# A change to a kernel

A Trainium2 kernel in raw Bass. Each change is traced through the code before it is run; then its result is given, and at the end why.

## The inputs

From the reference program:

~~~python
kernel_name = 'mk_cond_seq_d4_seqx_r8_6bc75e'
~~~

The reference program's inputs, by name, type and shape:

~~~text
x: float32 [16, 128, 128]
cond_1024: float32 [16, 128]
mask_BxSxSx11_ik0: int32 [16, 128, 128, 11]
mask_Bx1xSxS_ff0: float32 [16, 1, 128, 128]
L0_cond_ln_g: float32 [128]
L0_cond_ln_b: float32 [128]
L0_cond_Wg: float32 [128, 128]
L0_cond_bg: float32 [128]
L0_cond_Wb: float32 [128, 128]
L0_cond_bb: float32 [128]
L0_cond_Wqkv: float32 [384, 128]
L0_cond_bqkv: float32 [384]
L0_cond_Wp: float32 [128, 128]
L0_cond_bp: float32 [128]
L0_cond_W1: float32 [512, 128]
L0_cond_b1: float32 [512]
L0_cond_W2: float32 [128, 512]
L0_cond_b2: float32 [128]
L1_cond_W_self: float32 [128, 256]
L1_cond_b_self: float32 [128]
L1_cond_w_bias: float32 [11]
L1_cond_b_bias: float32 []
L1_cond_Wq: float32 [2, 128, 128]
L1_cond_bq: float32 [2, 128]
L1_cond_Wk: float32 [2, 128, 128]
L1_cond_bk: float32 [2, 128]
L1_cond_Wout: float32 [2, 16, 8, 128]
L1_cond_bout: float32 [2, 128]
L2_cond_ln_w: float32 [128]
L2_cond_ln_b: float32 [128]
L2_cond_cond_w: float32 [128, 256]
L2_cond_cond_b: float32 [256]
L2_cond_proj_in_w: float32 [128, 4096]
L2_cond_attn_proj_w: float32 [1024, 128]
L2_cond_attn_proj_b: float32 [128]
L2_cond_ff_proj_w: float32 [512, 128]
L2_cond_ff_proj_b: float32 [128]
L3_cond_w_proj: float32 [256, 128]
L3_cond_b_proj: float32 [256]
L3_cond_rms_weight: float32 [128]
~~~

## The kernel

This version passes the check below. Parts that the changes do not touch are left out, as marked.

~~~python
from contextlib import ExitStack
import concourse.bass as bass
from concourse import mybir
F32 = mybir.dt.float32
F32R = mybir.dt.float32r
BF16 = mybir.dt.bfloat16
I32 = mybir.dt.int32
ALU = mybir.AluOpType
ACT = mybir.ActivationFunctionType
AX = mybir.AxisListType.X
NB, S, D = 16, 128, 128
# ... lines 12 to 18 stand in the diff
NG, NL = 20, 11
HC = 6
NC1 = 3
H1P = HC * NC1
GM = 4
# ... lines 24 to 27 left out
EPS = 1e-5
NEG = -9000000000000000.0
BIG_ROUND = 12582912.0
# ... lines 31 to 41 left out
BC_COLS, BC_N = columns(("bv0", D), ("bp0", D), ("b_self", D), ("bout", 2 * D), ("attn_b", D), ("ff_b", D),
                        ("w_bias", NL), ("b_bias", 1))
COL_COLS, COL_N = columns(("bq1", 2), ("bk1", 2), ("part_q", 1), ("part_k", 1))
CST_COLS, CST_N = columns(("ident", P), ("bd_k", H0 * NG), ("bd_v", NC1 * HC * HD0), ("cos", ROT), ("sin", ROT), ("sel4", NC0), ("sel8", H2 // 2))
def need(engine, sem, value):
    if isinstance(value, int) and value <= 0:
        return
    engine.wait_ge(sem, value)
def slots(engine, slot, first, last, total):
    for t in range(first):
        slot(t, t % 2)
    with engine.Fori(first // 2, last // 2) as i:
        for u in range(2):
            slot(2 * i + u, u)
    for t in range(last, total):
        slot(t, t % 2)
def one(b):
    return slice(b, b + 1) if isinstance(b, int) else bass.ds(b, 1)
def live(b):
    return not isinstance(b, int) or 0 <= b < NB
def build(nc, x, cond_t, cond_r, w0, bias_qk0, w1, wc, rows, bc, cols, cst_d, adj, w2, attn_w, ff_w, mask, mask_t, out,
          upto=3, dump=None):
    ctx = ExitStack()
    with ctx:
        def sb(name, shape, dt=F32, where=ctx):
            return where.enter_context(nc.sbuf_tensor(name, shape, dt))
        def sem(name):
            return ctx.enter_context(nc.semaphore(name))
        bank = [ctx.enter_context(nc.psum_tensor(f"bank{i}", [P, 512], F32)) for i in range(8)]
        X = sb("X", [P, NB, D])
        bc_sb = sb("bc_sb", [P, BC_N])
        cols_sb = sb("cols_sb", [P, COL_N])
        cst_sb = sb("cst_sb", [P, CST_N])
        carrier = sb("carrier", [P, 1])
        identB = sb("identB", [P, P], BF16)
        sel0 = sb("sel0", [P, NC0, P], BF16)
        eps_c = sb("eps_c", [P, 1])
        neg_half = sb("neg_half", [P, NB])
        AB0T = sb("AB0T", [P, 2, NB])
        AB2T = sb("AB2T", [P, 2, NB])
# ... lines 82 to 90 left out
        def cst(name):
            a, b = CST_COLS[name]
            return cst_sb[:, a:b]
        ident = cst("ident")
# ... lines 95 to 102 left out
        sel12 = sb("sel12", [3 * NC0, NC0, S], BF16, l0)
        mean0 = sb("mean0", [P, NB, 2], F32, l0)
        rstd0 = sb("rstd0", [P, NB], F32, l0)
# ... lines 106 to 140 left out
        cabs = sb("cabs", [NB, D], F32, raw)
        wabs = sb("wabs", [P, 2 * D], F32, raw)
        onesP = sb("onesP", [P, P], F32, raw)
        sb2 = sb("sb2", [NB, 2 * D], F32, raw)
        R2 = sb("R2", [NB, 2 * D], F32, raw)
        R3 = sb("R3", [NB, 2 * D], F32, raw)
        emb3 = sb("emb3", [NB, 2 * D], F32, raw)
        cq = sb("cq", [NB, D], F32, raw)
        cq_s = sb("cq_s", [NB, 3], F32, raw)
        wq = sb("wq", [P, 2 * D], F32, raw)
        wq_s = sb("wq_s", [P, 3], F32, raw)
        cqT = sb("cqT", [P, NB], F32, raw)
        condT = sb("condT", [P, NB], F32, raw)
        condR = sb("condR", [NB, D], F32, raw)
# ... lines 155 to 158 left out
        st_all = sb("st_all", [P, NB, 6], F32, raw)
        raw.close()
        Bc = sb("Bc", [P, NB, 2, NG], F32, l1)
        xs = sb("xs", [P, D], F32, l1)
# ... lines 163 to 173 left out
        VW = sb("VW", [HC * NG, 2, 2, H1P, HD0 + 1], F32, l1)
        aff = sb("aff", [P, 2, H0 * NG], F32, l1)
        mx1 = sb("mx1", [P, 2, H0], F32, l1)
        ex1 = sb("ex1", [P, 2, H1P * NG], F32, l1)
        exT = sb("exT", [HC * NG, 2, NC1 * S], F32, l1)
# ... lines 179 to 225 left out
        scr3 = nc.dram_tensor("scr3", (NB, 2 * D), F32, kind="Internal").ap()
# ... lines 227 to 230 left out
        def row(name):
            a, b = ROW_COLS[name]
            return rows_sb[:, a:b]
        def w0c(name):
            a, b = W0_COLS[name]
            return w0_sb[:, a:b]
        def wcc(name):
# ... lines 238 to 247 stand in the diff
        d_out = sem("d_out")
        s_qp, s_qpr, d_scr1, d_qp = sem("s_qp"), sem("s_qpr"), sem("d_scr1"), sem("d_qp")
        d_adj = sem("d_adj")
        d_w2, d_wo, d_mask, d_scr3, d_ab3 = sem("d_w2"), sem("d_wo"), sem("d_mask"), sem("d_scr3"), sem("d_ab3")
        s_act = sem("s_act")
        s_q = sem("s_q")
        s_p = sem("s_p")
        s_cqT, s_R2, s_R2T, s_R3 = sem("s_cqT"), sem("s_R2"), sem("s_R2T"), sem("s_R3")
# ... lines 256 to 273 left out
        a_at = sem("a_at")
# ... lines 275 to 278 left out
        a_h1 = sem("a_h1")
# ... lines 280 to 292 left out
        b_xs = sem("b_xs")
        b_rs = sem("b_rs")
        b_nz = sem("b_nz")
        b_cp = sem("b_cp")
        b_xT = sem("b_xT")
# ... lines 298 to 301 left out
        b_sTs = sem("b_sTs")
# ... lines 303 to 312 left out
        b_ex = sem("b_ex")
        b_eT = sem("b_eT")
        b_eTs = sem("b_eTs")
        b_PV = sem("b_PV")
# ... lines 317 to 367 left out
        def _(sp):
            sp.dma_start(condT[:, :], cond_t).then_inc(d_cond, 16)
# ... lines 370 to 383 stand in the diff
            sp.wait_ge(s_R0, 3)
            sp.dma_start(scr0, R0[:, :]).then_inc(d_scr0, 16)
            sp.wait_ge(d_scr0, 16)
            sp.dma_start(AB0[:, :, :], scr0.rearrange("(o b) d -> o b d", o=1).to_broadcast([P, NB, 2 * D]))\
                .then_inc(d_ab0, 16)
            sp.dma_start(w1_sb[:, :], w1).then_inc(d_w1, 16)
# ... lines 390 to 398 left out
            sp.dma_start(QP1[:, :, :], scr1.rearrange("(o b) d -> o b d", o=1).to_broadcast([P, NB, D]))\
                .then_inc(d_qp, 16)
            if upto == 0:
# ... lines 402 to 415 stand in the diff
                    .then_inc(d_ab3, 16)
                sp.dma_start(maskN[:, :, :], mask.rearrange("b q k -> q b k")).then_inc(d_mask, 16)
                sp.dma_start(maskT[:, :, :], mask_t.rearrange("b k q -> k b q")).then_inc(d_mask, 16)
                sp.wait_ge(c_out, 1)
                if upto == 2:
                    sp.wait_ge(c_out, NB)
                    sp.dma_start(out.rearrange("b t d -> t b d"), X[:, :, :]).then_inc(d_out, 16)
                    sp.wait_ge(d_out, 16)
                else:
                    with sp.Fori(0, NB) as b:
                        sp.wait_ge(c_out, b + 1)
                        sp.dma_start(out[bass.ds(b, 1), :, :].rearrange("b t d -> t b d"), X[:, bass.ds(b, 1), :])\
                            .then_inc(d_out, 16)
                    sp.wait_ge(d_out, 16 * NB)
            if upto == 1:
                sp.wait_ge(b_x2, NB)
                sp.dma_start(out.rearrange("b t d -> t b d"), X[:, :, :]).then_inc(d_out, 16)
                sp.wait_ge(d_out, 16)
        @block.tensor
        def _(pe):
            def busy(n, into):
                for _ in range(n):
                    pe.matmul(into[:, :], identB[:, :], sel0[:, :, :].rearrange("p c s -> p (c s)"), start=True,
                              stop=True)
            pe.wait_ge(d_cond, 64)
            pe.matmul(bank[7][0:NB, 0:2 * D], condT[:, :], wcc("gb"), start=True, stop=True).then_inc(s_gb0, 1)
            pe.matmul(bank[5][0:NB, 0:D], condT[:, :], wcc("self_q"), start=True, stop=True).then_inc(s_qp, 1)
# ... lines 443 to 457 stand in the diff
            def l0_slot(t, u):
                g, f, e = t, t - 1, t - 2
                front, att, end = live(g), live(f), live(e)
# ... lines 461 to 463 left out
                def scores(r):
# ... lines 465 to 470 left out
                    for c in range(NC0):
                        w = wide(c)
                        last = pe.matmul(bank[3 + r % 3][:, c * S:w * S], pack[rows_r, v, 0, c, :],
# ... lines 474 to 476 left out
                def scores_t(r):
# ... lines 478 to 482 left out
                    for c in range(NC0):
# ... lines 484 to 486 left out
                        last = pe.matmul(dst[:, c * S:(c + 1) * S], sel0[32 * r:32 * r + 8, c, :], mT0[32 * r:32 * r + 8, :],
                                         start=False, stop=True)
                    last.then_inc(a_ST, 1)
                def values(r):
# ... lines 491 to 494 left out
                    for c in range(NC0):
                        n = G * r + c
                        w = min(n + 4, H0)
                        last = pe.matmul(bank[6][:, n * VW0:w * VW0], P0[:, r % 2, c * S:(c + 1) * S],
# ... lines 499 to 504 left out
                def project(n, c):
                    last = pe.matmul(bank[1 + n][:, c * S:(c + 1) * S], w0c("qk"[n])[:, c * P:(c + 1) * P],
# ... lines 507 to 527 left out
                if end:
                    if isinstance(e, int) and e == 0:
                        pe.wait_ge(d_w1, 16)
# ... lines 531 to 536 left out
                    for c in range(NC0):
                        project(0, c)
                if front:
                    need(pe, a_pack, 2 * g)
                    busy(BUSY, bank[2])
                if att:
                    need(pe, a_nm, 2 * f + 2)
                    need(pe, a_V, min(g + 1, NB) if isinstance(g, int) else g + 1)
                    pe.matmul(bank[7][:, 128:256], nm0[:, :], identB[:, :], start=True, stop=True)\
                        .then_inc(a_mT, 1)
# ... lines 547 to 549 left out
                if att:
# ... lines 551 to 553 left out
                if att:
# ... lines 555 to 557 left out
                if att:
                    values(0)
                if front:
                    project(1, 3)
# ... lines 562 to 584 stand in the diff
            pe.wait_ge(g_bc, 4)
            for n in range(NB // GM):
                last = pe.transpose(bank[1][:, n * GM * NG:(n + 1) * GM * NG],
                                    vb1[:, GM * n:GM * (n + 1), :].rearrange("p a c -> p (a c)"),
                                    ident[0:GM * NG, 0:GM * NG])
# ... lines 590 to 595 stand in the diff
                def weighted(d):
                    need(pe, b_eTs, 2 * e + 1 + d)
                    if d == 0:
                        need(pe, b_VW, e + 1)
# ... lines 600 to 614 stand in the diff
                        need(pe, b_kbd, 2 * a + 1 + d)
# ... lines 616 to 621 stand in the diff
                    for d in range(2):
                        pe.matmul(bank[1][:, 256 + NG * d:256 + NG * (d + 1)], w1c("k")[:, d * D:(d + 1) * D],
                                  selfT[:, v, 0:NG], start=True, stop=True)
                    for d in range(2):
                        last = pe.matmul(bank[1][:, d * S:(d + 1) * S], w1c("q")[:, d * D:(d + 1) * D],
# ... lines 627 to 648 stand in the diff
                              w1c("out"), start=True, stop=True).then_inc(b_kv, 1)
            slots(pe, l1_slot, 4, NB, NB + 3)
# ... lines 651 to 655 left out
            def l2_slot(t, u):
                g, f, a = t, t - 1, t - 2
                lead, front, att = live(g), live(f), live(a)
                v = 1 - u
                def project(j):
# ... lines 661 to 672 left out
                    if j < 6:
# ... lines 674 to 677 left out
                        last = pe.matmul(dst[:, :], uTl[:, v, :], w2h[:, cs], start=False, stop=True)
                    else:
                        c0 = FF if j == 6 else 0
                        for c in range(FF // P):
                            last = pe.matmul(dst[:, c * S:(c + 1) * S], w_ff[:, c0 + c * P:c0 + (c + 1) * P],
                                             uT2[:, v, :], start=True, stop=True)
                    last.then_inc(c_pj, 1)
                def turn(j):
# ... lines 686 to 690 left out
                    for c in range(4):
                        last = pe.transpose(bank[3][:, c * S:(c + 1) * S], qkt[:, j % 2, c * P:(c + 1) * P], ident)
                    last.then_inc(c_T, 1)
                def rough(r):
# ... lines 695 to 699 left out
                    for c in range(4):
                        last = pe.matmul(bank[7][:, c * S:(c + 1) * S], qkB[h0:h0 + 64, 0, c0 + c, :],
                                         qkB[h0:h0 + 64, 1, c0 + c, :], start=True, stop=True)
                    last.then_inc(c_G, 1)
                def scores_t(r):
# ... lines 705 to 710 left out
                    for c in range(4):
# ... lines 712 to 714 left out
                        last = pe.matmul(dst, sel2[h0:h0 + 24, c0 + c, :], mT2[h0:h0 + 24, :],
                                         start=False, stop=True)
                    last.then_inc(c_ST, 1)
                def values(r):
# ... lines 719 to 723 left out
                    for c in range(4):
                        last = pe.matmul(bank[6][:, c * (HD2 + 1):(c + 1) * (HD2 + 1)],
# ... lines 726 to 792 left out
                if att:
# ... lines 794 to 797 left out
                    for c in range(FF // P):
                        last = pe.matmul(bank[0][:, 384:512], ffT[:, u, c, :], w_fo[:, c, :], start=False,
# ... lines 800 to 807 left out
            slots(pe, l2_slot, 4, NB, NB + 2)
        @block.vector
        def _(dve):
            dve.wait_ge(s_gb0, 1)
            dve.wait_ge(d_cond, 64)
            dve.tensor_tensor(gb0[:, :], bank[7][0:NB, 0:2 * D], row("gb0"), ALU.add).then_inc(s_R0, 1)
            dve.wait_ge(s_R0, 1)
            dve.tensor_tensor(R0[:, D:2 * D], gb0[:, 0:D], row("ln_b0"), ALU.mult).then_inc(s_R0, 1)
            dve.tensor_tensor(R0[:, 0:D], gb0[:, 0:D], row("ln_g0"), ALU.mult)
            dve.wait_ge(s_R0, 2)
# ... lines 818 to 830 stand in the diff
                dve.tensor_copy(bqk_part[:, n, :], rest).then_inc(s_bq, 1)
                if n < 2:
                    dve.wait_ge(s_bq, 2 * n + 1)
# ... lines 834 to 839 stand in the diff
                instruction.then_inc(s_q, 1)
# ... lines 841 to 852 stand in the diff
                def maxima(r):
# ... lines 854 to 856 left out
                    dve.tensor_reduce(m0[:, r, :], bank[3 + r % 3][:, :].rearrange("p (c k) -> p c k", c=NC0),
                                      AX, ALU.max).then_inc(a_max, 1)
                def packed(n):
                    need(dve, a_rnd, 2 * g + 1 + n)
                    need(dve, a_ST, NC0 * (g - 1))
                    dve.tensor_tensor(pack[:, u, n, :, :].rearrange("p c s -> p (c s)"), bank[1 + n][:, :],
                                      rnd[:, n, :], ALU.subtract).then_inc(a_pack, 1)
# ... lines 864 to 901 left out
                if live(e):
                    need(dve, a_h1, e + 1)
                    dve.bn_stats(st0[:, :], h1[:, u, :]).then_inc(a_bn, 1)
                if live(e):
# ... lines 906 to 908 left out
                    dve.bn_aggr(mv0[:, u, :], st0[:, :]).then_inc(a_bn, 1)
                if live(e):
                    for n, (flt, lab, cnt, vb) in enumerate(((labF0, lab0, cnt0, vb0), (labF1, lab1, cnt1, vb1))):
                        need(dve, g_flt, 2 * e + 1 + n)
                        dve.tensor_reduce(cnt[:, e, :], flt[:, :].rearrange("p (m l) -> p m l", l=NL),
                                          AX, ALU.add).then_inc(g_cnt, 1)
                        need(dve, g_lab, 2 * e + 1 + n)
# ... lines 916 to 924 stand in the diff
                    dve.reciprocal(rc0[:, :], O[:, :, HD0]).then_inc(a_rc, 1)
                    need(dve, a_rc, f + 1)
                    need(dve, a_atT, f)
                    dve.scalar_tensor_tensor(out=at0[:, :].rearrange("p (h d) -> p h d", h=H0), in0=O[:, :, 0:HD0],
# ... lines 929 to 974 stand in the diff
            dve.wait_ge(g_cnt, 2 * NB)
            dve.wait_ge(g_vb, 2 * NB)
            for cnt, vb in ((cnt0, vb0), (cnt1, vb1)):
                dve.tensor_scalar(cnt[:, :, :], cnt[:, :, :], 0.0, NEG, ALU.is_le, ALU.mult).then_inc(g_bc, 1)
# ... lines 979 to 988 left out
            dve.wait_ge(g_bc, 6)
# ... lines 990 to 995 stand in the diff
                def affinity(d):
                    need(dve, b_S, 2 * a + 1 + d)
                    need(dve, b_ex, 2 * a - 1 + d)
                    dve.scalar_tensor_tensor(
                        out=aff[:, d, :].rearrange("p (h m) -> p h m", m=NG),
                        in0=bank[3 + d][:, 0:H0 * NG].rearrange("p (h m) -> p h m", m=NG), scalar=1.0 / HD0 ** 0.5,
                        in1=Bc[:, a, d, :].unsqueeze(1).to_broadcast([P, H0, NG]), op0=ALU.mult, op1=ALU.add)\
                        .then_inc(b_aff, 1)
                def maximum(d):
                    need(dve, b_aff, 2 * a + 1 + d)
# ... lines 1006 to 1014 stand in the diff
                    need(dve, b_xs, g + 1)
                    dve.tensor_reduce(rsum[:, :], xs[:, :], AX, ALU.add).then_inc(b_rs, 1)
                if live(a):
                    maximum(0)
                if live(g):
                    need(dve, b_rs, g + 1)
# ... lines 1021 to 1023 left out
                if live(g):
                    need(dve, b_nz, g + 1)
                    need(dve, b_self, g)
                    dve.scalar_tensor_tensor(out=cpart[:, :], in0=QP1[:, g, :], scalar=nz[:, :], in1=bcv("b_self"),
                                             op0=ALU.mult, op1=ALU.add).then_inc(b_cp, 1)
                if live(a):
                    maximum(1)
                if live(g):
                    need(dve, b_sf, g + 1)
                    need(dve, b_cp, g + 1)
                    need(dve, b_sB, g)
# ... lines 1035 to 1040 stand in the diff
                if live(e):
                    need(dve, b_rc, e + 1)
                    dve.tensor_tensor(on1[:, :, :].rearrange("p e (h d) -> p e h d", h=H0), O[:, :, :, 0:HD0],
                                      rc1[:, :, :].unsqueeze(3).to_broadcast([P, 2, H0, HD0]), ALU.mult)\
# ... lines 1045 to 1050 left out
                if live(f):
                    need(dve, b_kv, f + 1)
                    need(dve, b_PV, 2 * (f - 1))
                    dve.tensor_tensor(VW[:, v, :, :, 0:HD0],
                                      bank[2][0:HC * NG, 0:288].rearrange("p (e h d) -> p e h d", e=2, d=HD0),
                                      cst("bd_v")[0:HC * NG, :].rearrange("p (h d) -> p h d", d=HD0).unsqueeze(1)
                                      .to_broadcast([HC * NG, 2, H1P, HD0]), ALU.mult).then_inc(b_VW, 1)
                if live(e):
# ... lines 1059 to 1065 stand in the diff
            dve.wait_ge(e_l, NB)
            dve.memset(nm2[:, :], 0.0).then_inc(c_const, 1)
            dve.tensor_tensor(bsum2[:, :], bcv("attn_b"), bcv("ff_b"), ALU.add).then_inc(c_const, 1)
            inv_s = 1.41421 / 2.0 ** 0.5
            def l2_slot(t, u):
                g, f, a, e = t, t - 1, t - 2, t - 3
                lead, front, att, tail = live(g), live(f), live(a), live(e)
                v = 1 - u
                def masked(r):
                    need(dve, c_ST, 4 * a + r + 1)
                    need(dve, c_PV, 4 * a + r - 1)
                    dve.tensor_tensor(P2[:, r % 2, :].rearrange("p (h q) -> p h q", h=G),
                                      bank[4 + r % 2][:, :].rearrange("p (h q) -> p h q", h=G),
                                      maskT[:, one(a), :].to_broadcast([P, G, S]), ALU.add).then_inc(c_SM, 1)
# ... lines 1080 to 1089 left out
                def rotate(j):
# ... lines 1091 to 1096 left out
                    for n in range(2):
                        x0, x1 = (1 - n) * ROT // 2, n * ROT // 2
                        last = dve.tensor_tensor(rsin[:, :, x1:x1 + ROT // 2], src[:, :, x0:x0 + ROT // 2],
# ... lines 1100 to 1198 left out
                if front:
# ... lines 1200 to 1216 left out
                    dve.tensor_tensor(mr2[:, 1, :, :], mr2[:, 0, :, :], parts[:, :, 8:16], ALU.subtract)\
# ... lines 1218 to 1220 left out
                if tail:
                    need(dve, c_y, e + 1)
                    dve.tensor_tensor(X[:, e, :], y3[:, :], AB3[:, e, D:2 * D], ALU.add).then_inc(c_out, 1)
            slots(dve, l2_slot, 4, NB, NB + 3)
        @block.scalar
        def _(act):
            act.wait_ge(d_cond, 64)
# ... lines 1228 to 1239 stand in the diff
                    need(act, a_ST, NC0 * f + r + 1)
                    need(act, a_PV, NC0 * f + r - 1)
                    act.activation(P0[:, r % 2, :], bank[3 + (r + 1) % 3][:, :], ACT.Exp).then_inc(a_P, 1)
                def rounded(n):
# ... lines 1244 to 1246 left out
                    act.activation(rnd[:, n, :], bank[1 + n][:, :], ACT.Copy, scale=cols_sb[:, c0:c0 + 1])\
# ... lines 1248 to 1278 left out
            slots(act, l0_slot, 4, NB - 2, NB + 2)
            if upto < 1:
                return
            def l1_slot(t, u):
                g, f, a, e = t, t - 1, t - 2, t - 3
                v = 1 - u
                def exps(d):
                    need(act, b_sub, 2 * a + 1 + d)
                    need(act, b_eT, 2 * a - 1 + d)
                    act.activation(ex1[:, d, 0:H0 * NG], aff[:, d, :], ACT.Exp).then_inc(b_ex, 1)
                if live(g):
# ... lines 1290 to 1295 stand in the diff
                    need(act, b_kbd, 2 * f)
                    for d in range(2):
                        c0 = COL_COLS["bk1"][0] + d
                        act.activation(kT1[:, d, :], bank[1][:, 256 + NG * d:256 + NG * (d + 1)], ACT.Identity,
                                       bias=cols_sb[:, c0:c0 + 1]).then_inc(b_kT, 1)
                    for d in range(2):
# ... lines 1302 to 1312 stand in the diff
                if live(g):
                    cs = bass.ds(g * W2P, W2P)
                    act.activation(w2h[:, cs], w2raw[:, cs], ACT.Copy).then_inc(e_h, 1)
                    need(act, b_sT, g + 1)
                    need(act, b_q, g - 1)
                    act.activation(selfT[:, u, :], bank[0][:, 256:384], ACT.Copy).then_inc(b_sTs, 1)
                    act.activation(selfR[:, u, :, :],
                                   bank[0][:, 256:256 + NG].unsqueeze(1).to_broadcast([P, HC, NG]), ACT.Copy)\
                        .then_inc(b_sTs, 1)
            act.wait_ge(d_w2, 16)
            slots(act, l1_slot, 4, NB, NB + 3)
# ... lines 1324 to 1327 left out
            def l2_slot(t, u):
                g, f, a, e = t, t - 1, t - 2, t - 3
                lead, front, att, tail = live(g), live(f), live(a), live(e)
# ... lines 1331 to 1397 left out
                if att:
                    results(1)
                    need(act, c_tab, a)
                    act.activation(tab[:, :], eps_c[:, :], ACT.Exp).then_inc(c_tab, 1)
                if front:
                    need(act, c_mT, f + 1)
                    need(act, c_ST, 4 * f)
                    act.activation(mT2[:, :], bank[7][:, 0:128], ACT.Copy).then_inc(c_mTs, 1)
            slots(act, l2_slot, 4, NB, NB + 3)
        @block.gpsimd
        def _(pool):
            pool.memset(onesP[:, :], 1.0).then_inc(s_one, 1)
            pool.memset(eps_c[:, :], EPS).then_inc(s_const, 1)
            pool.memset(neg_half[:, :], -0.5).then_inc(s_const, 1)
            pool.memset(nm0[:, :], 0.0).then_inc(s_const, 1)
            for n in range(2):
# ... lines 1414 to 1429 stand in the diff
                if live(e):
                    need(pool, a_h1, e)
                    pool.tensor_tensor(xb0[:, :], X[:, e, :], bcv("bp0"), ALU.add).then_inc(a_xb, 1)
                if live(e):
                    for n, (flt, lab, parts, m) in enumerate(((labF0, lab0, P, NG), (labF1, lab1, GM * NG, GN))):
                        need(pool, g_flt, 2 * e + 1 + n)
                        need(pool, g_vb, 2 * e - 1 + n)
                        pool.tensor_tensor(lab[:, :].rearrange("p (m l) -> p m l", l=NL),
                                           flt[:, :].rearrange("p (m l) -> p m l", l=NL),
                                           w_lab[0:parts, :].unsqueeze(1).to_broadcast([parts, m, NL]),
                                           ALU.mult).then_inc(g_lab, 1)
                if live(e):
                    need(pool, a_bn, 2 * e + 2)
                    pool.tensor_tensor(ve0[:, :], mv0[:, u, 1:2], eps_c[:, :], ALU.add).then_inc(a_ve, 1)
# ... lines 1444 to 1458 left out
            def l1_slot(t, u):
# ... lines 1460 to 1491 left out
            def l2_slot(t, u):
                g, f, a, e = t, t - 1, t - 2, t - 3
                lead, front, att, tail = live(g), live(f), live(a), live(e)
# ... lines 1495 to 1530 left out
    (wq, bq), (wk, bk), (wv, bv) = (per_head(t) for t in range(3))
# ... lines 1532 to 1546 left out
    bc = np.concatenate([placed(bv).reshape(-1)] + [g[k].reshape(-1) for k in (
        "L0_cond_bp", "L1_cond_b_self", "L1_cond_bout", "L2_cond_attn_proj_b", "L2_cond_ff_proj_b",
        "L1_cond_w_bias", "L1_cond_b_bias")])[None]
    part = np.arange(P) % 32 // HD0
    part_q, part_k = np.array([0, 1, 0, 1], np.float32)[part], np.array([0, 0, 1, 1], np.float32)[part]
    cols = np.stack([*g["L1_cond_bq"], *g["L1_cond_bk"], part_q, part_k], axis=1)
# ... lines 1553 to 1557 left out
    cst = np.concatenate([np.eye(P, dtype=np.float32), bd_k, np.tile(bd_v, (1, NC1)), cos, cos, -sin, sin,
                          (np.arange(P)[:, None] % NC0 == np.arange(NC0)[None]).astype(np.float32),
                          (np.arange(P)[:, None] % 8 == np.arange(8)[None]).astype(np.float32)], axis=1)
# ... lines 1561 to 1582 left out
~~~

## The check

Each version is built for the chip and then run in the instruction-level simulator with its race detector on. The run must end, and the outputs must be finite and agree with the reference within bounds. A version can fail by a data race, a semaphore race, a deadlock, NaN or inf, wrong values, a read of memory that it has not written, or a refusal by the build. The simulator fills memory that was never written with NaN and refuses most reads of bytes that still belong to an earlier tile. The race detector takes semaphore waits and drains, with what follows from them, as order. Queue order serves between TensorE's matmuls and transposes, except in the row-tile case below; on another engine it does not order a compute instruction's write after an earlier compute instruction's read, whatever the distance. It also counts as data races, when nothing orders them, two engines on one PSUM bank and 32-partition quadrant, reads included; two matmuls from different row tiles of one tiling mode into one bank and quadrant; and two Pool instructions in which different Q7 cores both read or both write the same 16 partitions, the cores being counted from each operand's start partition. A wait on an engine's compute instruction covers its earlier compute instructions. Most reads of SBUF or PSUM bytes last written under another tensor's name are refused, padding included.

## Change 1, to the kernel above

~~~diff
--- before.py
+++ after.py
@@ -12,7 +12,9 @@
 P = 128
 H0, HD0 = 16, 8
 WARM = 12
-BUSY = 4
+START = 16
+FILL = 4
+BUSY = 3
 VW0 = 32
 G = 4
 NC0 = H0 // G
@@ -238,10 +240,10 @@
             a, b = WC_COLS[name]
             return wc_sb[:, a:b]
         d_x = [sem(f"d_x{n}") for n in range(4)]
-        d_cond, d_w0, d_bc, d_w1 = sem("d_cond"), sem("d_w0"), sem("d_bc"), sem("d_w1")
+        d_cond, d_cst, d_w0, d_bc, d_w1 = sem("d_cond"), sem("d_cst"), sem("d_w0"), sem("d_bc"), sem("d_w1")
         d_scr0, d_ab0, d_bqk = sem("d_scr0"), sem("d_ab0"), sem("d_bqk")
         s_const = sem("s_const")
-        s_idr = sem("s_idr")
+        s_sel = sem("s_sel")
         s_gb0, s_R0, s_R0T, s_AB0T = sem("s_gb0"), sem("s_R0"), sem("s_R0T"), sem("s_AB0T")
         s_st, s_mean0, s_ve, s_rstd0 = sem("s_st"), sem("s_mean0"), sem("s_ve"), sem("s_rstd0")
         s_bq = sem("s_bq")
@@ -370,14 +372,15 @@
             sp.dma_start(condR[:, :], cond_r).then_inc(d_cond, 16)
             sp.dma_start(wc_sb[:, :], wc).then_inc(d_cond, 16)
             sp.dma_start(rows_sb[:, :], rows.to_broadcast([NB, ROW_N])).then_inc(d_cond, 16)
-            sp.dma_start(cst_sb[:, :], cst_d).then_inc(d_bc, 16)
+            sp.dma_start(cst_sb[:, :], cst_d).then_inc(d_cst, 16)
             sp.dma_start(w0_sb[:, :], w0).then_inc(d_w0, 16)
             sp.dma_start(bqk_raw[:, :], bias_qk0).then_inc(d_w0, 16)
             x_tok = x.rearrange("b t d -> t b d")
             for n in range(4):
                 sp.dma_start(X[:, 4 * n:4 * n + 4, :], x_tok[:, 4 * n:4 * n + 4, :]).then_inc(d_x[n], 16)
-            sp.dma_start(bc_sb[:, :], bc.to_broadcast([P, BC_N])).then_inc(d_bc, 16)
-            sp.dma_start(cols_sb[:, :], cols).then_inc(d_bc, 16)
+                if n == 0:
+                    sp.dma_start(bc_sb[:, :], bc.to_broadcast([P, BC_N])).then_inc(d_bc, 16)
+                    sp.dma_start(cols_sb[:, :], cols).then_inc(d_bc, 16)
             sp.wait_ge(s_bq, 5)
             for n in range(3):
                 sp.dma_start(bqk[NC0 * n:NC0 * (n + 1), :], bqk_part[:, n, :]).then_inc(d_bqk, 16)
@@ -402,14 +405,14 @@
                 sp.wait_ge(a_x1, NB)
                 sp.dma_start(out.rearrange("b t d -> t b d"), X[:, :, :]).then_inc(d_out, 16)
                 sp.wait_ge(d_out, 16)
-            sp.wait_ge(s_R3, 2)
-            sp.dma_start(scr3, R3[:, :]).then_inc(d_scr3, 16)
-            sp.wait_ge(d_scr3, 16)
             n2 = 3 * H2 * HD2
             sp.dma_start(w2raw[:, :], w2[:, 0:n2]).then_inc(d_w2, 16)
             sp.dma_start(w_ff[:, :], w2[:, n2:n2 + 2 * FF]).then_inc(d_wo, 16)
             sp.dma_start(w_at[:, :, :], attn_w.rearrange("(c p) n -> p c n", p=P)).then_inc(d_wo, 16)
             sp.dma_start(w_fo[:, :, :], ff_w.rearrange("(c p) n -> p c n", p=P)).then_inc(d_wo, 16)
+            sp.wait_ge(s_R3, 2)
+            sp.dma_start(scr3, R3[:, :]).then_inc(d_scr3, 16)
+            sp.wait_ge(d_scr3, 16)
             if upto >= 2:
                 sp.wait_ge(b_x2, NB)
                 sp.dma_start(AB3[:, :, :], scr3.rearrange("(o b) d -> o b d", o=1).to_broadcast([P, NB, 2 * D]))\
@@ -443,15 +446,15 @@
             pe.wait_ge(s_act, 1)
             pe.matmul(bank[4][0:NB, 0:2 * D], siluT[:, :], wcc("sb"), start=True, stop=True).then_inc(s_p, 1)
             pe.wait_ge(s_R0, 3)
-            pe.wait_ge(d_bc, 48)
+            pe.wait_ge(d_cst, 16)
             for n in range(2):
                 last = pe.transpose(bank[6][:, n * NB:(n + 1) * NB], R0[:, n * D:(n + 1) * D], ident[0:NB, 0:NB])
             last.then_inc(s_R0T, 1)
             pe.wait_ge(s_one, 1)
             pe.wait_ge(s_q, 1)
             pe.matmul(bank[3][:, 0:1], onesP[:, :], wq_s[:, 0:1], start=True, stop=True).then_inc(s_p, 1)
-            pe.wait_ge(s_const, 7)
-            pe.wait_ge(s_idr, 1)
+            pe.wait_ge(s_sel, 3)
+            busy(START, bank[6])
             pe.wait_ge(d_w0, 32)
             pe.wait_ge(d_bqk, 48)
             pe.wait_ge(s_AB0T, 1)
@@ -562,23 +565,29 @@
                 if att:
                     scores_t(2)
                     values(1)
+                    if isinstance(g, int) and g == 2:
+                        pe.wait_ge(a_h1, 1)
+                        pe.wait_ge(s_q, 16)
+                        pe.wait_ge(s_R2, 3)
+                        pe.transpose(bank[0][:, 0:NB], cq[:, :], ident[0:NB, 0:NB]).then_inc(s_p, 1)
+                        for n in range(2):
+                            last = pe.transpose(bank[0][:, (n + 1) * NB:(n + 2) * NB], R2[:, n * D:(n + 1) * D],
+                                                ident[0:NB, 0:NB])
+                        last.then_inc(s_R2T, 1)
+                    if isinstance(g, int) and g == 3:
+                        pe.wait_ge(a_h1, 2)
+                        pe.matmul(bank[0][0:NB, 0:2 * D], cqT[:, :], wq[:, :], start=True, stop=True).then_inc(s_p, 1)
                     scores_t(3)
                     values(2)
                     values(3)
                 if isinstance(g, int) and g == 0:
-                    second_setup()
-            def second_setup():
-                pe.wait_ge(s_q, 16)
-                pe.transpose(bank[5][:, 0:NB], cq[:, :], ident[0:NB, 0:NB]).then_inc(s_p, 1)
-                pe.wait_ge(s_R2, 3)
-                for n in range(2):
-                    last = pe.transpose(bank[4][:, n * NB:(n + 1) * NB], R2[:, n * D:(n + 1) * D], ident[0:NB, 0:NB])
-                last.then_inc(s_R2T, 1)
-                pe.wait_ge(s_cqT, 1)
-                pe.matmul(bank[3][0:NB, 0:2 * D], cqT[:, :], wq[:, :], start=True, stop=True).then_inc(s_p, 1)
-                busy(WARM, bank[6])
-                pe.wait_ge(s_cqT, 2)
-                pe.wait_ge(s_R3, 2)
+                    pe.wait_ge(s_q, 2)
+                    pe.wait_ge(s_R2, 1)
+                    busy(WARM, bank[6])
+                if isinstance(g, int) and g == 2:
+                    pe.wait_ge(s_cqT, 2)
+                if isinstance(g, int) and g == 3:
+                    pe.wait_ge(s_R3, 1)
             slots(pe, l0_slot, 4, NB - 2, NB + 2)
             if upto < 1:
                 return
@@ -590,6 +599,7 @@
             last.then_inc(g_bcT, 1)
             pe.wait_ge(g_bc, 5)
             pe.wait_ge(a_h1, NB)
+            pe.wait_ge(a_at, NB)
             def l1_slot(t, u):
                 g, f, a, e = t, t - 1, t - 2, t - 3
                 v = 1 - u
@@ -600,15 +610,12 @@
                         need(pe, b_on, e)
                     w = HC * (HD0 + 1)
                     for c in range(NC1):
-                        last = pe.matmul(bank[7][:, (NC1 * d + c) * w:(NC1 * d + c + 1) * w],
+                        n = min(c + 2, NC1)
+                        last = pe.matmul(bank[7][:, (NC1 * d + c) * w:(NC1 * d + n) * w],
                                          exT[:, d, c * S:(c + 1) * S],
-                                         VW[:, v, d, c * HC:(c + 1) * HC, :].rearrange("p h d -> p (h d)"),
+                                         VW[:, v, d, c * HC:n * HC, :].rearrange("p h d -> p (h d)"),
                                          start=True, stop=True)
                     last.then_inc(b_PV, 1)
-                if live(g):
-                    need(pe, b_xs, g + 1)
-                    need(pe, b_sTs, 2 * g)
-                    pe.transpose(bank[0][:, 0:S], xs[:, :], ident).then_inc(b_xT, 1)
                 if live(a):
                     for d in range(2):
                         need(pe, b_qs, 2 * a + 2)
@@ -616,6 +623,18 @@
                         need(pe, b_aff, 2 * a - 1 + d)
                         pe.matmul(bank[3 + d][:, 0:H0 * NG], qT1[:, u, d, :], kbd[:, u, d, :], start=True,
                                   stop=True).then_inc(b_S, 1)
+                if live(g):
+                    need(pe, b_xs, g + 1)
+                    need(pe, b_sTs, 2 * g)
+                    pe.transpose(bank[0][:, 0:S], xs[:, :], ident).then_inc(b_xT, 1)
+                if live(e):
+                    for d in range(2):
+                        need(pe, b_ex, 2 * e + 1 + d)
+                        need(pe, b_eTs, 2 * e - 1 + d)
+                        for c in range(NC1):
+                            last = pe.transpose(bank[5 + d][0:HC * NG, c * S:(c + 1) * S],
+                                                ex1[:, d, c * HC * NG:(c + 1) * HC * NG], ident)
+                        last.then_inc(b_eT, 1)
                 if live(f):
                     need(pe, b_sTs, 2 * f + 2)
                     need(pe, b_qs, 2 * f)
@@ -627,22 +646,16 @@
                                          selfT[:, v, :], start=True, stop=True)
                     last.then_inc(b_q, 1)
                 if live(g):
+                    if not live(e):
+                        busy(FILL, bank[6])
                     need(pe, b_xTs, g + 1)
                     pe.matmul(bank[0][:, 128:256], xT1[:, :], w1c("self"), start=True, stop=True).then_inc(b_sf, 1)
                 if live(e):
-                    for d in range(2):
-                        need(pe, b_ex, 2 * e + 1 + d)
-                        need(pe, b_eTs, 2 * e - 1 + d)
-                        for c in range(NC1):
-                            last = pe.transpose(bank[5 + d][0:HC * NG, c * S:(c + 1) * S],
-                                                ex1[:, d, c * HC * NG:(c + 1) * HC * NG], ident)
-                        last.then_inc(b_eT, 1)
+                    weighted(0)
+                    weighted(1)
                 if live(g):
                     need(pe, b_self, g + 1)
                     pe.transpose(bank[0][:, 256:384], selfTok[:, :], ident).then_inc(b_sT, 1)
-                if live(e):
-                    weighted(0)
-                    weighted(1)
                 if live(f):
                     need(pe, b_VW, f)
                     pe.matmul(bank[2][0:HC * NG, 0:288], selfR[:, v, :, :].rearrange("p r m -> p (r m)"),
@@ -818,13 +831,6 @@
             dve.tensor_tensor(R0[:, D:2 * D], R0[:, D:2 * D], gb0[:, D:2 * D], ALU.add).then_inc(s_R0, 1)
             dve.wait_ge(s_qp, 1)
             dve.tensor_copy(qp_r[:, :], bank[5][0:NB, 0:D]).then_inc(s_qpr, 1)
-            for b in range(NB):
-                if b % 4 == 0:
-                    dve.wait_ge(d_x[b // 4], 16)
-                dve.bn_stats(st_all[:, b, :], X[:, b, :]).then_inc(s_st, 1)
-            for b in range(NB):
-                dve.wait_ge(s_st, b + 1)
-                dve.bn_aggr(mean0[:, b, :], st_all[:, b, :]).then_inc(s_mean0, 1)
             dve.wait_ge(d_w0, 32)
             rest = bqk_raw[:, :]
             for n in range(3):
@@ -834,6 +840,10 @@
                     dve.tensor_tensor(bqk_rest[:, n, :], rest, bqk_part[:, n, :], ALU.subtract).then_inc(s_bq, 1)
                     dve.wait_ge(s_bq, 2 * n + 2)
                     rest = bqk_rest[:, n, :]
+            dve.wait_ge(d_x[0], 16)
+            dve.bn_stats(st_all[:, 0, :], X[:, 0, :]).then_inc(s_st, 1)
+            dve.wait_ge(s_st, 1)
+            dve.bn_aggr(mean0[:, 0, :], st_all[:, 0, :]).then_inc(s_mean0, 1)
             steps = iter(range(1, 100))
             def step(instruction):
                 k = next(steps)
@@ -841,12 +851,50 @@
                 dve.wait_ge(s_q, k)
             dve.wait_ge(s_act, 3)
             step(dve.tensor_reduce(wq_s[:, 0:1], wabs[:, :], AX, ALU.add))
-            dve.wait_ge(s_mean0, NB)
-            dve.wait_ge(s_rstd0, 1)
+            dve.wait_ge(s_p, 1)
+            dve.tensor_tensor(sb2[:, :], bank[4][0:NB, 0:2 * D], row("cond_b"), ALU.add).then_inc(s_R2, 1)
             def input_of(n):
                 need(dve, a_xnT, n)
                 dve.tensor_scalar(xn[:, :], X[:, n, :], mean0[:, n, 0:1], rstd0[:, one(n)],
                                   ALU.subtract, ALU.mult).then_inc(a_xn, 1)
+            dve.wait_ge(s_rstd0, 1)
+            input_of(0)
+            for b in range(1, NB):
+                if b % 4 == 0:
+                    dve.wait_ge(d_x[b // 4], 16)
+                dve.bn_stats(st_all[:, b, :], X[:, b, :]).then_inc(s_st, 1)
+            for b in range(1, NB):
+                dve.wait_ge(s_st, b + 1)
+                dve.bn_aggr(mean0[:, b, :], st_all[:, b, :]).then_inc(s_mean0, 1)
+            dve.wait_ge(s_p, 2)
+            step(dve.tensor_scalar(wq_s[:, 1:2], bank[3][:, 0:1], 1.0 / (2 * D * D), EPS, ALU.mult, ALU.max))
+            dve.wait_ge(s_const, 5)
+            dve.wait_ge(d_bc, 32)
+            def second_setup():
+                dve.wait_ge(s_R2, 1)
+                dve.scalar_tensor_tensor(out=R2[:, D:2 * D], in0=sb2[:, 0:D], scalar=1.0, in1=row("ln_b2"),
+                                         op0=ALU.add, op1=ALU.mult).then_inc(s_R2, 1)
+                dve.scalar_tensor_tensor(out=R2[:, 0:D], in0=sb2[:, 0:D], scalar=1.0, in1=row("ln_w2"),
+                                         op0=ALU.add, op1=ALU.mult)
+                dve.wait_ge(s_R2, 2)
+                dve.tensor_tensor(R2[:, D:2 * D], R2[:, D:2 * D], sb2[:, D:2 * D], ALU.add).then_inc(s_R2, 1)
+                step(dve.tensor_reduce(cq_s[:, 0:1], cabs[:, :], AX, ALU.max))
+                step(dve.tensor_scalar(cq_s[:, 0:1], cq_s[:, 0:1], EPS, None, ALU.max))
+                step(dve.tensor_scalar(cq_s[:, 2:3], cq_s[:, 0:1], 1.0 / 127.0, None, ALU.mult))
+                step(dve.reciprocal(cq_s[:, 1:2], cq_s[:, 2:3]))
+                step(dve.tensor_scalar(cq[:, :], condR[:, :], cq_s[:, 1:2], None, ALU.mult))
+                step(dve.tensor_scalar(cq[:, :], cq[:, :], BIG_ROUND, None, ALU.add))
+                step(dve.tensor_scalar(cq[:, :], cq[:, :], BIG_ROUND, 127.0, ALU.subtract, ALU.min))
+                step(dve.tensor_scalar(cq[:, :], cq[:, :], -128.0, cq_s[:, 2:3], ALU.max, ALU.mult))
+                step(dve.tensor_tensor(cq[:, :], cq[:, :], condR[:, :], ALU.subtract))
+                step(dve.reciprocal(wq_s[:, 2:3], wq_s[:, 1:2]))
+                step(dve.tensor_scalar(wq[:, :], wcc("proj"), wq_s[:, 2:3], None, ALU.mult))
+                step(dve.tensor_scalar(wq[:, :], wq[:, :], BIG_ROUND, None, ALU.add))
+                step(dve.tensor_scalar(wq[:, :], wq[:, :], BIG_ROUND, 1.0, ALU.subtract, ALU.min))
+                step(dve.tensor_tensor(cq[:, :], cq[:, :], condR[:, :], ALU.add))
+                step(dve.tensor_scalar(wq[:, :], wq[:, :], -1.0, wq_s[:, 1:2], ALU.max, ALU.mult))
+                step(dve.tensor_tensor(wq[:, :], wq[:, :], wcc("proj"), ALU.subtract))
+                step(dve.tensor_tensor(wq[:, :], wq[:, :], wcc("proj"), ALU.add))
             def l0_slot(t, u):
                 g, f, e, z = t, t - 1, t - 2, t - 3
                 v = 1 - u
@@ -916,9 +964,26 @@
                         dve.tensor_reduce(vb[:, e, :], lab[:, :].rearrange("p (m l) -> p m l", l=NL),
                                           AX, ALU.add).then_inc(g_vb, 1)
                 if live(g + 1):
+                    if isinstance(g, int) and g == 0:
+                        dve.wait_ge(s_rstd0, 2)
                     input_of(g + 1)
                 if live(g):
                     packed(1)
+                if isinstance(t, int) and t == 1:
+                    second_setup()
+                if isinstance(t, int) and t == 2:
+                    dve.wait_ge(s_p, 3)
+                    dve.wait_ge(s_R2T, 1)
+                    dve.tensor_copy(cqT[:, :], bank[0][:, 0:NB]).then_inc(s_cqT, 1)
+                    dve.tensor_copy(AB2T[:, :, :], bank[0][:, NB:3 * NB].rearrange("p (n b) -> p n b", n=2))\
+                        .then_inc(s_cqT, 1)
+                if isinstance(t, int) and t == 3:
+                    dve.wait_ge(s_p, 4)
+                    dve.tensor_tensor(emb3[:, :], bank[0][0:NB, 0:2 * D], row("b_proj"), ALU.add).then_inc(s_R3, 1)
+                    dve.wait_ge(s_R3, 1)
+                    dve.tensor_copy(R3[:, D:2 * D], emb3[:, D:2 * D])
+                    dve.scalar_tensor_tensor(out=R3[:, 0:D], in0=emb3[:, 0:D], scalar=1.0, in1=row("rms_w"),
+                                             op0=ALU.add, op1=ALU.mult).then_inc(s_R3, 1)
                 if live(f):
                     need(dve, a_PV, NC0 * f + NC0)
                     O = bank[6][:, 0:H0 * VW0].rearrange("p (h d) -> p h d", h=H0)
@@ -929,46 +994,6 @@
                                              scalar=1.0 / D ** 0.5,
                                              in1=rc0[:, :].unsqueeze(2).to_broadcast([P, H0, HD0]),
                                              op0=ALU.mult, op1=ALU.mult).then_inc(a_at, 1)
-            input_of(0)
-            dve.wait_ge(s_p, 1)
-            dve.tensor_tensor(sb2[:, :], bank[4][0:NB, 0:2 * D], row("cond_b"), ALU.add).then_inc(s_R2, 1)
-            dve.wait_ge(s_R2, 1)
-            dve.scalar_tensor_tensor(out=R2[:, D:2 * D], in0=sb2[:, 0:D], scalar=1.0, in1=row("ln_b2"),
-                                     op0=ALU.add, op1=ALU.mult).then_inc(s_R2, 1)
-            dve.scalar_tensor_tensor(out=R2[:, 0:D], in0=sb2[:, 0:D], scalar=1.0, in1=row("ln_w2"),
-                                     op0=ALU.add, op1=ALU.mult)
-            dve.wait_ge(s_R2, 2)
-            dve.tensor_tensor(R2[:, D:2 * D], R2[:, D:2 * D], sb2[:, D:2 * D], ALU.add).then_inc(s_R2, 1)
-            step(dve.tensor_reduce(cq_s[:, 0:1], cabs[:, :], AX, ALU.max))
-            step(dve.tensor_scalar(cq_s[:, 0:1], cq_s[:, 0:1], EPS, None, ALU.max))
-            step(dve.tensor_scalar(cq_s[:, 2:3], cq_s[:, 0:1], 1.0 / 127.0, None, ALU.mult))
-            step(dve.reciprocal(cq_s[:, 1:2], cq_s[:, 2:3]))
-            step(dve.tensor_scalar(cq[:, :], condR[:, :], cq_s[:, 1:2], None, ALU.mult))
-            step(dve.tensor_scalar(cq[:, :], cq[:, :], BIG_ROUND, None, ALU.add))
-            step(dve.tensor_scalar(cq[:, :], cq[:, :], BIG_ROUND, 127.0, ALU.subtract, ALU.min))
-            step(dve.tensor_scalar(cq[:, :], cq[:, :], -128.0, cq_s[:, 2:3], ALU.max, ALU.mult))
-            step(dve.tensor_tensor(cq[:, :], cq[:, :], condR[:, :], ALU.subtract))
-            dve.wait_ge(s_p, 2)
-            step(dve.tensor_scalar(wq_s[:, 1:2], bank[3][:, 0:1], 1.0 / (2 * D * D), EPS, ALU.mult, ALU.max))
-            step(dve.reciprocal(wq_s[:, 2:3], wq_s[:, 1:2]))
-            step(dve.tensor_scalar(wq[:, :], wcc("proj"), wq_s[:, 2:3], None, ALU.mult))
-            step(dve.tensor_scalar(wq[:, :], wq[:, :], BIG_ROUND, None, ALU.add))
-            step(dve.tensor_scalar(wq[:, :], wq[:, :], BIG_ROUND, 1.0, ALU.subtract, ALU.min))
-            step(dve.tensor_tensor(cq[:, :], cq[:, :], condR[:, :], ALU.add))
-            step(dve.tensor_scalar(wq[:, :], wq[:, :], -1.0, wq_s[:, 1:2], ALU.max, ALU.mult))
-            step(dve.tensor_tensor(wq[:, :], wq[:, :], wcc("proj"), ALU.subtract))
-            step(dve.tensor_tensor(wq[:, :], wq[:, :], wcc("proj"), ALU.add))
-            dve.wait_ge(s_p, 3)
-            dve.tensor_copy(cqT[:, :], bank[5][:, 0:NB]).then_inc(s_cqT, 1)
-            dve.wait_ge(s_R2T, 1)
-            dve.tensor_copy(AB2T[:, :, :], bank[4][:, 0:2 * NB].rearrange("p (n b) -> p n b", n=2)).then_inc(s_cqT, 1)
-            dve.wait_ge(s_p, 4)
-            dve.tensor_tensor(emb3[:, :], bank[3][0:NB, 0:2 * D], row("b_proj"), ALU.add).then_inc(s_R3, 1)
-            dve.wait_ge(s_R3, 1)
-            dve.tensor_copy(R3[:, D:2 * D], emb3[:, D:2 * D])
-            dve.scalar_tensor_tensor(out=R3[:, 0:D], in0=emb3[:, 0:D], scalar=1.0, in1=row("rms_w"), op0=ALU.add,
-                                     op1=ALU.mult).then_inc(s_R3, 1)
-            dve.wait_ge(s_const, 7)
             slots(dve, l0_slot, 4, NB - 2, NB + 3)
             if upto < 1:
                 return
@@ -990,6 +1015,11 @@
             dve.wait_ge(a_x1, NB)
             dve.wait_ge(d_qp, 16)
             dve.wait_ge(g_pad, 3)
+            dve.wait_ge(d_scr3, 16)
+            def staged(n):
+                need(dve, b_xT, n)
+                need(dve, b_rs, n)
+                dve.tensor_copy(xs[:, :], X[:, n, :]).then_inc(b_xs, 1)
             def l1_slot(t, u):
                 g, f, a, e = t, t - 1, t - 2, t - 3
                 v = 1 - u
@@ -1006,9 +1036,6 @@
                     dve.tensor_reduce(mx1[:, d, :], aff[:, d, :].rearrange("p (h m) -> p h m", m=NG), AX,
                                       ALU.max).then_inc(b_mx, 1)
                 O = bank[7][:, 0:2 * H1P * (HD0 + 1)].rearrange("p (e h d) -> p e h d", e=2, d=HD0 + 1)[:, :, 0:H0, :]
-                if live(g):
-                    need(dve, b_xT, g)
-                    dve.tensor_copy(xs[:, :], X[:, g, :]).then_inc(b_xs, 1)
                 if live(a):
                     affinity(0)
                 if live(g):
@@ -1035,6 +1062,8 @@
                     need(dve, b_sT, g)
                     dve.tensor_tensor(selfTok[:, :], cpart[:, :], bank[0][:, 128:256], ALU.add)\
                         .then_inc(b_self, 1)
+                if live(g + 1):
+                    staged(g + 1)
                 if live(e):
                     need(dve, b_PV, 2 * e + 2)
                     dve.reciprocal(rc1[:, :, :], O[:, :, :, HD0]).then_inc(b_rc, 1)
@@ -1059,7 +1088,8 @@
                     need(dve, b_sum, 2 * e + 2)
                     dve.scalar_tensor_tensor(out=X[:, e, :], in0=sum1[:, 1, :], scalar=0.0, in1=X[:, e, :],
                                              op0=ALU.max, op1=ALU.add).then_inc(b_x2, 1)
-            slots(dve, l1_slot, 4, NB, NB + 3)
+            staged(0)
+            slots(dve, l1_slot, 4, NB - 2, NB + 3)
             if upto < 2:
                 return
             dve.wait_ge(b_x2, NB)
@@ -1228,12 +1258,17 @@
             act.activation(siluT[:, :], condT[:, :], ACT.Silu).then_inc(s_act, 1)
             act.activation(cabs[:, :], condR[:, :], ACT.Abs).then_inc(s_act, 1)
             act.activation(wabs[:, :], wcc("proj"), ACT.Abs).then_inc(s_act, 1)
-            act.wait_ge(d_bc, 48)
-            act.activation(identB[:, :], ident, ACT.Copy).then_inc(s_idr, 1)
+            act.wait_ge(d_cst, 16)
+            act.activation(identB[:, :], ident, ACT.Copy).then_inc(s_sel, 1)
+            act.activation(sel0[:, :, :], cst("sel4").unsqueeze(2).to_broadcast([P, NC0, P]), ACT.Copy)\
+                .then_inc(s_sel, 1)
+            act.activation(sel12[:, :, :], cst("sel4")[0:3 * NC0, :].unsqueeze(2).to_broadcast([3 * NC0, NC0, S]),
+                           ACT.Copy).then_inc(s_sel, 1)
             act.wait_ge(s_R0T, 1)
             act.activation(AB0T[:, :, :], bank[6][:, 0:2 * NB].rearrange("p (n b) -> p n b", n=2), ACT.Copy)\
                 .then_inc(s_AB0T, 1)
             act.wait_ge(s_AB0T, 1)
+            act.wait_ge(d_bc, 32)
             def l0_slot(t, u):
                 g, f, e = t, t - 1, t - 2
                 def exps(r):
@@ -1290,6 +1325,11 @@
                     need(act, b_xT, g + 1)
                     need(act, b_sf, g)
                     act.activation(xT1[:, :], bank[0][:, 0:S], ACT.Copy).then_inc(b_xTs, 1)
+                if live(e):
+                    for d in range(2):
+                        need(act, b_eT, 2 * e + 1 + d)
+                        need(act, b_PV, 2 * e - 1 + d)
+                        act.activation(exT[:, d, :], bank[5 + d][0:HC * NG, 0:NC1 * S], ACT.Copy).then_inc(b_eTs, 1)
                 if live(f):
                     need(act, b_q, f + 1)
                     need(act, b_S, 2 * (f - 1))
@@ -1302,11 +1342,6 @@
                         c0 = COL_COLS["bq1"][0] + d
                         act.activation(qT1[:, v, d, :], bank[1][:, d * S:(d + 1) * S], ACT.Identity,
                                        bias=cols_sb[:, c0:c0 + 1]).then_inc(b_qs, 1)
-                if live(e):
-                    for d in range(2):
-                        need(act, b_eT, 2 * e + 1 + d)
-                        need(act, b_PV, 2 * e - 1 + d)
-                        act.activation(exT[:, d, :], bank[5 + d][0:HC * NG, 0:NC1 * S], ACT.Copy).then_inc(b_eTs, 1)
                 if live(a):
                     exps(0)
                     exps(1)
@@ -1414,16 +1449,16 @@
                 pool.memset(V0[:, n, :, HD0], 1.0)
                 pool.memset(V0[:, n, :, HD0 + 1:VW0], 0.0).then_inc(s_const, 1)
             pool.wait_ge(s_const, 5)
-            pool.wait_ge(s_mean0, NB)
-            pool.tensor_tensor(rstd0[:, :], mean0[:, :, 1], eps_c[:, :].to_broadcast([P, NB]), ALU.add)\
-                .then_inc(s_ve, 1)
-            pool.wait_ge(s_ve, 1)
-            pool.tensor_tensor(rstd0[:, :], rstd0[:, :], neg_half[:, :], ALU.pow).then_inc(s_rstd0, 1)
-            pool.wait_ge(d_bc, 48)
-            pool.tensor_copy(sel12[:, :, :], cst("sel4")[0:3 * NC0, :].unsqueeze(2).to_broadcast([3 * NC0, NC0, S]))\
-                .then_inc(s_const, 1)
-            pool.tensor_copy(sel0[:, :, :], cst("sel4").unsqueeze(2).to_broadcast([P, NC0, P]))\
-                .then_inc(s_const, 1)
+            def deviations(first, end):
+                pool.wait_ge(s_mean0, end)
+                pool.tensor_tensor(rstd0[:, first:end], mean0[:, first:end, 1],
+                                   eps_c[:, :].to_broadcast([P, end - first]), ALU.add).then_inc(s_ve, 1)
+                pool.wait_ge(s_ve, 1 if first == 0 else 2)
+                pool.tensor_tensor(rstd0[:, first:end], rstd0[:, first:end], neg_half[:, first:end], ALU.pow)\
+                    .then_inc(s_rstd0, 1)
+            deviations(0, 1)
+            deviations(1, NB)
+            pool.wait_ge(d_bc, 32)
             w_lab = bcv("w_bias")
             def l0_slot(t, u):
                 f, e = t - 1, t - 2
~~~

### Trace

1. Hunks in order.
- Constants: `START = 16`, `FILL = 4`, `BUSY = 3`.
- Semaphores: `d_cst` added, `s_idr` replaced by `s_sel`.
- SP: `cst_sb` counts on `d_cst`; `bc_sb` and `cols_sb` follow the first X quarter; the `scr3` store moves after the w2 loads.
- PE prologue: waits on `d_cst` and `s_sel`, plus a new `busy(START, bank[6])`.
- PE L0: second setup is spread over slots 0, 2 and 3, in bank 0.
- PE L1: waits `a_at`; scores, transposes and `weighted` reordered; `weighted` widened; `busy(FILL, bank[6])` added.
- DVE: statistics split 1 + 15, second setup moved into slots 1 to 3, `staged(n)` for `xs`.
- ACT: makes `identB`, `sel0`, `sel12`; `exT` copies earlier.
- Pool: `deviations` in two parts, selector copies removed.

2. SP counts. `d_cst` reaches 16 with `cst_sb` alone. `d_bc` now has two DMAs, 32. The shown ACT, DVE and Pool waits become 32, which is the full count, and the PE's old 48 becomes `d_cst` 16. A possible leftover wait of 48 would hang, but every such wait shown is changed. Counts agree.

3. Selectors. ACT runs `wait_ge(d_cst, 16)` and then three activations, each incrementing `s_sel`: `identB`, `sel0`, `sel12`. PE waits `s_sel` at 3, so both operands of `busy` are written under their own names. The removed Pool copies took two counts of `s_const`: two constants plus `nm0` plus two V0 memsets leave 5. DVE now waits `s_const` at 5 and Pool at 5. This closes.

4. The new prologue fill. PE order is:
- `pe.transpose(bank[6][:, n * NB:(n + 1) * NB], ...)` twice, with `s_R0T` incremented by the second;
- waits `s_one` 1 and `s_q` 1, and a matmul to bank 3;
- `pe.wait_ge(s_sel, 3)`;
- `busy(START, bank[6])`;
- `d_w0`, `d_bqk`, and only then `pe.wait_ge(s_AB0T, 1)`.

`busy` issues `pe.matmul(into[:, :], ..., start=True, stop=True)`. Its moving operand is 4 * 128 = 512 columns, so each of the 16 matmuls overwrites the whole 2 KiB of bank 6 on 128 partitions.

5. Who reads bank 6 there? ACT, after the three selectors, does `act.wait_ge(s_R0T, 1)` and then `act.activation(AB0T[:, :, :], bank[6][:, 0:2 * NB]...)` with `.then_inc(s_AB0T, 1)`. Columns 0 to 31 hold the transposed R0. The question is whether anything makes the first fill matmul wait for this read.
- `s_sel` 3 is met by the `sel12` activation, which comes before the AB0T read in ACT's queue. It says nothing of the later read.
- `s_q` 1 comes from DVE's `wq_s` reduction, behind `s_act` 3, which ACT also increments earlier.
- `s_one` comes from a Pool memset.
- `s_p` is PE's own.
- `s_R0T` orders the transposes before the read, not the read before the fill.

The one semaphore that covers the read, `s_AB0T`, is waited after the fill. So the fill writes and the ACT read are unordered, on the same bytes. The Trainium skill's PSUM page makes a TensorE write with a ScalarE read of one bank and quadrant a collision, which the hardware does not arbitrate. If the fill lands first, AB0T also takes selector products in place of R0, so values would be wrong as well.

6. Could the old order have hidden this? In the earlier lines the PE waited `s_const`, `s_idr`, the loads and `s_AB0T` in a row with no bank 6 write between them. The conflict belongs to the new line. Nothing in the left-out lines can intervene, because the hunk prints the PE lines from the transposes through `s_AB0T` consecutively.

7. Startup hang before that point? DVE: `s_bq` steps need `d_w0`; then `d_x[0]`; one `bn_stats`, one `bn_aggr`; `s_act` 3; step 1 sets `s_q` to 1. None of these waits on the fill. Pool's `deviations(0, 1)` needs `s_mean0` 1, and `s_ve` 1 follows. DVE's `s_rstd0` 1 then holds, and the remaining 15 statistics allow `deviations(1, NB)` with `s_ve` 2. SP's `s_bq` 5 is met independently of PE. PE therefore reaches the fill.

8. Second setup counts. Step 1 is the reduction and step 2 the scale `wq_s[:, 1:2]`. `second_setup` makes steps 3 to 19, the second add of `condR` to `cq` being step 16, which is what PE awaits at g = 2. `s_R2` reaches 3 there. The g = 3 matmul reads `cqT` and `wq`: PE waited `s_cqT` 2 at the end of slot 2, and DVE finished step 19 in slot 1 before those copies. DVE copies bank 0 in its slot 2 after `s_p` 3 and `s_R2T` 1, and reads bank 0 in slot 3 after `s_p` 4. PE leaves slots 2 and 3 after `s_cqT` 2 and `s_R3` 1. No cycle shows: DVE slot 1 precedes the PE slot 2 transposes, which precede DVE's bank 0 copies in slot 2.

9. L1. `weighted` at c = 0 and 1 writes two widths of 54 columns, and the next c overwrites the second; c = 2 writes one. The two directions end at 6 * 54 = 324 columns, inside 512. At c = 1 of d = 0, n = 3 ends at 162, so d = 1 is untouched. `xs`: `staged(n)` waits `b_xT` n and `b_rs` n, covering both readers of the previous contents. `busy(FILL, bank[6])` runs while e is not live: t = 0 to 2. Bank 6 then carries no L1 transpose, and `a_at` NB at entry covers the earlier `at0` reads of bank 6. These close.

10. Weighing. The fill in step 4 against ACT's AB0T read in step 5 is unordered on every schedule and lies in the prologue, ahead of all loops. The values it can spoil come after the race itself. The forecast is a data race on PSUM bank 6, between the matmuls of `busy(START, bank[6])` and the activation that writes `AB0T`.

Verdict before the run: it fails with a data race (chance of passing: 4 in 100).

### Result

The version failed with a data race.

~~~text
PsumBankConflict: PSUM bank conflict (core 0): PE WRITE(bank6) and the earlier Activation READ(bank6) both use PSUM bank 6, partitions 0-31, and nothing orders them: the earlier instruction is Activation instruction #7 and engine PE is only synchronized with Activation instructions through #6.
Prior Instruction I-4700 : ACT Activation wait:S[s_R0T]>=1 out=[dt.float32@AB0T_set:[[32, 128], [1, 32]]] in=[dt.float32@bank6_set:[[512, 128], [1, 32]], 0, 1, 0] func=ActivationFunctionType.Copy  update:S[s_AB0T]++1
Current Instruction I-147 :  PE Matmult wait:S[s_sel]>=3 out=[dt.float32@bank6_set:[[512, 128], [1, 512]]] in=[dt.bfloat16@sel0_set:[[512, 128], [1, 512]], dt.bfloat16@identB_set:[[128, 128], [1, 128]]] start_tensor_calc=True stop_tensor_calc=True tile_size=(128, 128) tile_position=(0, 0) 
~~~

## Trying a fix

Step 5 found this: Matmult I-147 is the first of `busy(START, bank[6])`; its `s_sel` 3 reaches only Activation #6, `sel12`, while I-4700, #7, is the `AB0T` read. The existing `s_AB0T` wait must precede the fill; `s_R0T` suffices for ACT to supply it.

~~~diff
--- before.py
+++ after.py
@@ -455,8 +455,8 @@
             pe.matmul(bank[3][:, 0:1], onesP[:, :], wq_s[:, 0:1], start=True, stop=True).then_inc(s_p, 1)
             pe.wait_ge(s_sel, 3)
+            pe.wait_ge(s_AB0T, 1)
             busy(START, bank[6])
             pe.wait_ge(d_w0, 32)
             pe.wait_ge(d_bqk, 48)
-            pe.wait_ge(s_AB0T, 1)
             def l0_slot(t, u):
                 g, f, e = t, t - 1, t - 2
~~~

The wait on `s_AB0T` puts every fill matmul after ACT's read of bank 6. ACT needs only `d_cond`, `d_cst` and the earlier `s_R0T` there, so no cycle arises and no count changes. `busy(FILL, bank[6])` and `busy(WARM, bank[6])` look covered. The remaining risk is a second fault behind the first, chiefly the earlier w2 loads or the moved setup meeting storage whose placement is left out. Chance of passing: 80 in 100.

The patched version passed the check.

The pass confirms the missing order and its repair; the patched version was not run on a chip. The patch cures the fault and undoes no line of the change, but the fill can no longer overlap ACT's `AB0T` read. "The existing `s_AB0T` wait must precede the fill" is too strong: a fill in a bank without a pending reader, such as bank 2 by the printed lines, needs no such wait.

## Why change 1 failed

The deciding rule is that two engines on one PSUM bank and quadrant need an order, and a wait on an engine's compute instruction covers that instruction and its earlier compute instructions, never the next. It rests on the check and the Trainium skill's PSUM page. Before the change, the first printed PE write to the bank after the transposes came behind the `AB0T` wait. On a chip, that page has such a collision raise `PSUM_COLLISION` and spoil the read data (not run).

The trace in hindsight. Steps 4 and 5 decided it: the fill's full-bank write, then the waits shown not to cover the read.

Four supporting statements are false. Step 2: "the shown ACT, DVE and Pool waits become 32" holds of Pool alone, since ACT's old 48 becomes `d_cst` 16 and the `d_bc` 32 waits of ACT and DVE are new; the counts still agree. Step 7: "SP's `s_bq` 5 is met independently of PE" overlooks that DVE, before its `s_bq` increments, waits `s_gb0` and `s_qp`, which PE matmuls increment; those matmuls precede the fill, so the step's conclusion stands. Step 8: "the second add of `condR` to `cq` being step 16" miscalls it: the earlier `tensor_tensor` of `cq` with `condR` is a subtract, so this is the only add. Step 10: "ahead of all loops" overlooks `for n in range(2)`, the transpose loop before the fill.

Step 9 could not check every earlier reader and writer of bank 6, since some lines are left out. The failing run shows the PE reaching the fill, as step 7 concludes, but did not settle steps 8 and 9; the patched version keeps the lines they treat and passes, so the check found no second fault there.

To carry over. When matmuls are aimed at a PSUM bank, find each other engine's last earlier access, read or write, to the same bank and quadrants. Check that a wait covers it: on that instruction, on a later compute instruction or drain of its engine, or through another engine that has itself waited for it. A wait on the instruction before it does not.
